# A change to a kernel

A Trainium2 kernel in Tile. Each change is traced through the code before it is run; then its result is given, and at the end why.

## The inputs

The reference program's inputs, by name, type and shape:

~~~text
x: float32 [625, 1024]
src: int32 [20000]
dst: int32 [20000]
edge_type_2: int32 [20000]
L0_gnn_ln_weight: float32 [1024]
L0_gnn_W_rel: float32 [2, 1024, 286]
L0_gnn_W_root: float32 [1024, 286]
L0_gnn_conv_bias: float32 [286]
L0_gnn_wo_weight: float32 [286, 1024]
L0_ffn_rW: float32 [1024, 8]
L0_ffn_rb: float32 [8]
L0_ffn_W1: float32 [8, 1024, 256]
L0_ffn_b1: float32 [8, 256]
L0_ffn_W2: float32 [8, 256, 1024]
L0_ffn_b2: float32 [8, 1024]
L0_ffn_sW1: float32 [2, 1024, 256]
L0_ffn_sb1: float32 [2, 256]
L0_ffn_sW2: float32 [2, 256, 1024]
L0_ffn_sb2: float32 [2, 1024]
~~~

## The kernel

This version passes the check below.

~~~python
from contextlib import ExitStack
import concourse.bass as bass
import concourse.tile as tile
from concourse import mybir
from concourse._compat import with_exitstack
from concourse.masks import make_identity
F32 = mybir.dt.float32
F32R = mybir.dt.float32r
F16 = mybir.dt.float16
I32 = mybir.dt.int32
AF = mybir.ActivationFunctionType
ALU = mybir.AluOpType
AX = mybir.AxisListType
N = 625
NP = 626
D = 1024
E = 20000
R = 2
F = 286
FP = 288
H = 256
NE = 8
NS = 2
TP = 125
NT = N // TP
KD = D // 128
HK = H // 128
LN_EPS = 1e-5
T5_EPS = 1e-6
EP = 125
EC = E // EP
ER = EC // 2
SH = 313
SPLIT = 2048.0
ROUND = 1.5 * 2.0**23
CB = 8
NB = EC // CB
WIN = 63
BASE_STEP = 31
BASE_0 = -14
DVE_BLOCKS = ()
EARLY = 12
KEYS = R * N
DK = R * TP
RANKS = (1, 5, 2, 6, 3, 7, 4, 0)
CAPS = (2, 1, 2, 1, 2, 1, 2, 3)
CT0 = [sum(CAPS[:k]) for k in range(NE + 1)]
T0 = CT0[NE]
LATE = 128 * CT0[NE - 1]
XT = 5
NTILE = T0 + XT
UNITS = []
for _k in range(NE):
    for _a in range(0, CAPS[_k], 2):
        UNITS.append((_k, CT0[_k] + _a, min(2, CAPS[_k] - _a)))
FM = F - 256
ST = 96
def block_base(b):
    return BASE_STEP * b + BASE_0
@with_exitstack
def gnn_ffn_kernel(
    ctx: ExitStack,
    tc: tile.TileContext,
    x: bass.AP,
    src: bass.AP,
    dst: bass.AP,
    edge_type: bass.AP,
    ln_w: bass.AP,
    W_rel: bass.AP,
    W_root: bass.AP,
    conv_bias: bass.AP,
    wo: bass.AP,
    rW: bass.AP,
    rb: bass.AP,
    W1: bass.AP,
    b1: bass.AP,
    W2: bass.AP,
    b2: bass.AP,
    sW1: bass.AP,
    sb1: bass.AP,
    sW2: bass.AP,
    sb2: bass.AP,
    out: bass.AP,
):
    nc = tc.nc
    const = ctx.enter_context(tc.tile_pool(name="const", bufs=1))
    small = ctx.enter_context(tc.tile_pool(name="small", bufs=3))
    mem = ctx.enter_context(tc.tile_pool(name="mem", bufs=1))
    dram = ctx.enter_context(tc.tile_pool(name="dram", bufs=1, space=bass.MemoryType.DRAM))
    psum = ctx.enter_context(tc.tile_pool(name="psum", bufs=1, space=bass.MemoryType.PSUM))
    gnn = ExitStack()
    gmem = gnn.enter_context(tc.tile_pool(name="gmem", bufs=1))
    early = ExitStack()
    emem = early.enter_context(tc.tile_pool(name="emem", bufs=1))
    proj = ExitStack()
    pmem = proj.enter_context(tc.tile_pool(name="pmem", bufs=1, side="right"))
    def ps(tag, name):
        return psum.tile([128, 512], F32, tag=tag, name=name, bufs={"mm": 3, "ct": 3, "cb": 2}[tag])
    def column_pair(name):
        return [mem.tile([128, KD, NP], F32R, tag=f"col{i}", name=f"{name}{i}") for i in range(2)]
    def row_tile(shape, dtype, name):
        return mem.tile(shape, dtype, tag="row", name=name, bufs=5)
    def pair_tile(shape, dtype, name):
        return mem.tile(shape, dtype, tag="pair", name=name, bufs=2)
    def bcast_rows(v, parts):
        return bass.AP(tensor=v.tensor, offset=v.offset, ap=[[0, parts], [1, v.shape[0]]])
    def mm3(o, a, b, start, stop):
        nc.tensor.matmul(o, a[0], b[0], start=start, stop=False)
        nc.tensor.matmul(o, a[0], b[1], start=False, stop=False)
        nc.tensor.matmul(o, a[1], b[0], start=False, stop=stop)
    def low_part(lo, value, hi):
        nc.vector.tensor_tensor(lo, value, hi.bitcast(F32), op=ALU.subtract)
    xh = mem.tile([TP, NT, D], F32, name="xh")
    root = gmem.tile([TP, NT, 256 + ST], F32, name="root")
    lnw = root.rearrange("p t f -> p (t f)")[:, :D]
    wraw = {}
    def load_x(*tiles):
        for t in tiles:
            nc.sync.dma_start(xh[:, t, :], x[t * TP : (t + 1) * TP, :])
    def load_wg(r):
        v = (W_rel[r] if r < R else W_root).rearrange("(q k) f -> q k f", k=KD)
        if r < R:
            w = pair_tile([128, KD, F], F32, f"wgr_{r}")
            wraw[r] = [w[:, : KD // 2], w[:, KD // 2 :]]
        else:
            wraw[r] = [row_tile([128, KD // 2, F], F32, f"wgr_{r}_{i}") for i in range(2)]
        for i in range(2):
            nc.sync.dma_start(wraw[r][i], v[:, i * KD // 2 : (i + 1) * KD // 2])
    load_x(0)
    nc.scalar.dma_start(lnw, bcast_rows(ln_w, TP))
    load_wg(0)
    load_x(1, 2)
    hns = {0: row_tile([TP, KD, 128], F32, "hn_0")}
    ei = row_tile([ER, 3, 2, EP], I32, "ei")
    for i, v in enumerate((dst, edge_type, src)):
        nc.sync.dma_start(ei[:, i], v.rearrange("(h r p) -> r h p", h=2, p=EP))
    load_x(3, 4)
    load_wg(1)
    iota = const.tile([128, SH + 1], F16, name="iota")
    nc.gpsimd.iota(iota, pattern=[[1, SH + 1]], base=0, channel_multiplier=0,
                   allow_small_or_imprecise_dtypes=True)
    ident = const.tile([128, 128], F32, name="ident")
    make_identity(nc, ident)
    steps = const.tile([128, 2, 128], F16, name="steps")
    nc.vector.tensor_sub(steps[:, 1, :127], ident[:, 1:], ident[:, :127])
    nc.vector.tensor_scalar(steps[:, 0, :127], steps[:, 1, :127], 0.5, None, op0=ALU.mult)
    ones16 = const.tile([TP, 128], F16, name="ones16")
    nc.gpsimd.memset(ones16, 1.0)
    blk = const.tile([ER, 2], I32, name="blk")
    nc.gpsimd.iota(blk, pattern=[[ER, 2]], base=0, channel_multiplier=1)
    base2 = const.tile([ER, 2], F32, name="base2")
    nc.vector.tensor_scalar(blk, blk, 3, None, op0=ALU.arith_shift_right)
    nc.vector.tensor_scalar(base2, blk, 2.0 * BASE_STEP, 2.0 * BASE_0 - 0.5, op0=ALU.mult, op1=ALU.add)
    eT = emem.tile([EP, 3, EC], F32, name="eT")
    nkey, srcm, sval = eT[:, 0], eT[:, 1], eT[:, 2]
    def edges():
        ef = row_tile([ER, 3, 2, EP], F32, "ef")
        tmp = emem.tile([ER, 2, EP], F32, name="etmp")
        nc.vector.scalar_tensor_tensor(ef[:, 0], ei[:, 0], 2.0, ei[:, 1], op0=ALU.mult, op1=ALU.add)
        nc.vector.scalar_tensor_tensor(tmp, ei[:, 1], -1.0, ei[:, 1], op0=ALU.add, op1=ALU.mult)
        nc.vector.tensor_scalar(tmp, tmp, 0.0, 8192.0, op0=ALU.not_equal, op1=ALU.mult)
        nc.vector.tensor_add(ef[:, 0], ef[:, 0], tmp)
        for h in range(2):
            nc.vector.tensor_scalar(ef[:, 0, h], ef[:, 0, h], -1.0, base2[:, h : h + 1], op0=ALU.mult, op1=ALU.add)
        nc.vector.tensor_scalar(tmp, ei[:, 2], SH - 0.5, None, op0=ALU.is_gt)
        nc.vector.scalar_tensor_tensor(ef[:, 1], tmp, -float(SH), ei[:, 2], op0=ALU.mult, op1=ALU.add)
        nc.vector.tensor_scalar(ef[:, 2], tmp, SPLIT - 1.0, 1.0, op0=ALU.mult, op1=ALU.add)
        p = ps("mm", "p_edges")
        pv = p[:EP, : 3 * EC].rearrange("p (q h r) -> p q h r", q=3, h=2)
        for q in range(3):
            for h in range(2):
                nc.tensor.transpose(pv[:, q, h, :], ef[:, q, h, :], ident[:ER, :ER])
        nc.vector.tensor_copy(eT, p[:EP, : 3 * EC].rearrange("p (q c) -> p q c", q=3))
    ok = const.tile([TP, 1], F32, name="ok")
    n_far = const.tile([1, 1], I32, name="n_far")
    def outside():
        far = emem.tile([EP, EC + 1], F32, name="far")
        nc.vector.tensor_scalar(far[:, :EC], nkey, float(WIN), None, op0=ALU.add)
        nc.vector.tensor_mul(far[:, :EC], far[:, :EC], far[:, :EC])
        nc.vector.tensor_scalar(far[:, :EC], far[:, :EC], float(WIN) ** 2, None, op0=ALU.is_gt)
        nc.vector.tensor_reduce(far[:, EC:], far[:, :EC], axis=AX.X, op=ALU.add)
        far16 = emem.tile([EP, 1], F16, name="far16")
        nc.vector.tensor_copy(far16, far[:, EC:])
        p = ps("mm", "p_far")
        nc.tensor.matmul(p[:TP, :1], ones16[:, :TP], far16, start=True, stop=True)
        nc.vector.tensor_copy(n_far, p[:1, :1])
        nc.vector.tensor_scalar(ok, p[:TP, :1], 0.5, None, op0=ALU.is_lt)
    cb = emem.tile([TP, F], F32, name="cb")
    nc.scalar.dma_start(cb, bcast_rows(conv_bias, TP))
    rb_t = const.tile([TP, NE], F32, name="rb_t")
    nc.scalar.dma_start(rb_t, bcast_rows(rb, TP))
    rw_t = emem.tile([128, KD, NE], F32, name="rw_t")
    nc.scalar.dma_start(rw_t, rW.rearrange("(q k) e -> q k e", k=KD))
    NB1 = NS + NE
    vec = emem.tile([NB1, H], F32, name="vec")
    nc.scalar.dma_start(vec[:NS], sb1)
    nc.scalar.dma_start(vec[NS:], b1)
    def rsqrt(a, name):
        n = a.shape[-1]
        c = small.tile([TP, 3, 2 * NT], F32, tag="rsq", name=name)
        r, q, o = (c[:, i, :n] for i in range(3))
        nc.scalar.activation(r, a, AF.Ln)
        nc.scalar.activation(r, r, AF.Exp, scale=-0.5)
        nc.vector.tensor_mul(q, r, a)
        nc.vector.tensor_mul(q, q, r)
        nc.vector.tensor_scalar(q, q, -0.5, 1.5, op0=ALU.mult, op1=ALU.add)
        nc.vector.tensor_mul(o, r, q)
        return o
    def stats(row, mv, name):
        st = small.tile([TP, 2, 6], F32, tag="st", name=name + "s")
        for s in range(2):
            nc.vector.bn_stats(st[:, s, :], row[:, s * 512 : (s + 1) * 512])
        nc.vector.bn_aggr(mv, st.rearrange("p a b -> p (a b)"))
    def grouped(row):
        return row.rearrange("p (q k) -> p k q", k=KD)
    mvs = small.tile([TP, NT, 2], F32, name="mvs", bufs=1)
    rows = small.tile([TP, 3, NT], F32, name="rows", bufs=1)
    rstd, one, shift = (rows[:, i] for i in range(3))
    def center(t):
        stats(xh[:, t, :], mvs[:, t], f"ln1_{t}")
        if t not in hns:
            hns[t] = row_tile([TP, KD, 128], F32, f"hn_{t}")
        nc.vector.scalar_tensor_tensor(hns[t], grouped(xh[:, t, :]), mvs[:, t, :1], grouped(lnw),
                                       op0=ALU.subtract, op1=ALU.mult)
    def scales(t0, t1):
        n, name = t1 - t0, f"ln1_{t0}"
        mean, var = mvs[:, t0:t1, 0], mvs[:, t0:t1, 1]
        a = small.tile([TP, 2 * NT], F32, tag="nrm", name=name + "a")
        nc.vector.tensor_scalar(a[:, :n], var, 1.0 + T5_EPS, T5_EPS * LN_EPS, op0=ALU.mult, op1=ALU.add)
        nc.vector.tensor_scalar(a[:, n : 2 * n], var, LN_EPS, None, op0=ALU.add)
        r = rsqrt(a[:, : 2 * n], name + "r")
        nc.vector.tensor_copy(rstd[:, t0:t1], r[:, :n])
        nc.vector.tensor_scalar(one[:, t0:t1], r[:, n : 2 * n], 1.0, None, op0=ALU.add)
        nc.vector.scalar_tensor_tensor(shift[:, t0:t1], mean, -1.0, r[:, n : 2 * n], op0=ALU.mult, op1=ALU.mult)
    def to_columns(t, row, col, tags):
        for g in range(2):
            p = ps(tags[g], f"p_t{g}_{t}")
            pv = p[:, : 4 * TP].rearrange("p (k n) -> p k n", k=4)
            for k in range(4):
                nc.tensor.transpose(pv[:, k, :], row[:, 4 * g + k, :], ident[:TP, :TP])
            o = [c[:, 4 * g : 4 * g + 4, t * TP : (t + 1) * TP] for c in col]
            nc.scalar.copy(o[0], pv)
            low_part(o[1], pv, o[0])
    wg = {}
    def split_wg(r):
        hi = pmem.tile([128, KD, F], F32R, tag=f"wgh{r}", name=f"wgh_{r}")
        lo = pmem.tile([128, KD, F], F32R, tag=f"wgl{r}", name=f"wgl_{r}")
        for i in range(2):
            k = slice(i * KD // 2, (i + 1) * KD // 2)
            nc.scalar.copy(hi[:, k], wraw[r][i])
            low_part(lo[:, k], wraw[r][i], hi[:, k])
        wg[r] = (hi, lo)
    def project(m, r):
        p = ps("mm", f"p_proj_{m}_{r}")
        o = p[:TP, :F]
        rng = slice(m * TP, (m + 1) * TP)
        for k in range(KD):
            mm3(o, [c[:, k, rng] for c in nT], [c[:, k, :] for c in wg[r]], k == 0, k == KD - 1)
        scale = rstd[:, m : m + 1]
        if r < R:
            nc.scalar.activation(P[0][:, m, r, :F], o, AF.Copy, scale=scale)
            nc.vector.scalar_tensor_tensor(P[1][:, m, r, :F], o, scale, P[0][:, m, r, :F].bitcast(F32),
                                           op0=ALU.mult, op1=ALU.subtract)
        else:
            nc.scalar.activation(root[:, m, :F], o, AF.Copy, scale=scale)
            nc.gpsimd.tensor_add(root[:, m, :F], root[:, m, :F], cb)
    U = {}
    def count_block(b):
        p = ps("cb", f"p_cnt_{b}")
        for j in range(CB):
            c = b * CB + j
            oh_k = emem.tile([EP, 128], F16, tag="oh_k", name=f"ohk_{c}", bufs=8)
            if b in DVE_BLOCKS:
                nc.vector.tensor_scalar(oh_k, iota[:EP, :128], nkey[:, c : c + 1], 0.0, op0=ALU.add, op1=ALU.is_gt)
            else:
                nc.scalar.activation(oh_k, iota[:EP, :128], AF.Sign, bias=nkey[:, c : c + 1])
            oh_s = emem.tile([EP, SH + 1], F16, tag="oh_s", name=f"ohs_{c}", bufs=8)
            nc.vector.tensor_scalar(oh_s, iota[:EP, : SH + 1], srcm[:, c : c + 1], sval[:, c : c + 1],
                                    op0=ALU.is_equal, op1=ALU.mult)
            nc.tensor.matmul(p[:, : SH + 1], oh_k, oh_s, start=(j == 0), stop=(j == CB - 1))
        u = emem.tile([128, 2 * SH], F16, tag="U", name=f"U_{b}", bufs=5)
        t = emem.tile([128, SH], F32, tag="Ut", name=f"Ut_{b}", bufs=2)
        nc.scalar.activation(t, p[:, :SH], AF.Copy, scale=1.0 / SPLIT, bias=ROUND)
        nc.scalar.activation(u[:, SH:], t, AF.Copy, bias=-ROUND)
        last = nc.vector.scalar_tensor_tensor(u[:, :SH], u[:, SH:], -SPLIT, p[:, :SH], op0=ALU.mult, op1=ALU.add)
        U[b] = u
        return last.ins
    def block_keys(b):
        lo = R * block_base(b)
        return lo, lo + R * WIN
    CT = {}
    def blocks_of(d):
        return [b for b in range(NB) if block_keys(b)[0] < DK * (d + 1) and block_keys(b)[1] > DK * d]
    def source_major(d):
        pc = [ps("ct", f"p_ct_{d}_{i}") for i in range(3)]
        for n, b in enumerate(blocks_of(d)):
            k0, k1 = block_keys(b)
            a, z = max(k0, DK * d), min(k1, DK * (d + 1))
            for m in range(NT):
                at = 256 * (m % 2) + a - DK * d
                nc.tensor.matmul(pc[m // 2][:TP, at : at + z - a], U[b][:, m * TP : (m + 1) * TP],
                                 steps[:, int(b in DVE_BLOCKS), a - k0 : z - k0], start=(n == 0 and m % 2 == 0),
                                 stop=(b == blocks_of(d)[-1]), skip_group_check=True)
        ct = row_tile([TP, NT, R, TP], F32R, f"ct_{d}")
        for i in range(3):
            w = 2 if i < 2 else 1
            pv = pc[i][:TP].rearrange("p (m c) -> p m c", m=2)[:, :w, :DK].rearrange(
                "p m (n r) -> p m r n", r=R)
            nc.scalar.activation(ct[:, 2 * i : 2 * i + w], pv, AF.Copy, scale=ok)
        CT[d] = ct
    def means(d, r, p):
        o = root[:, d, :F]
        inv = small.tile([TP, 2], F32, tag="inv", name=f"inv_{d}_{r}")
        nc.vector.tensor_scalar(inv[:, 0:1], p[:TP, F : F + 1], 1.0, None, op0=ALU.max)
        nc.vector.reciprocal(inv[:, 1:2], inv[:, 0:1])
        nc.vector.scalar_tensor_tensor(o, p[:TP, :F], inv[:, 1:2], o, op0=ALU.mult, op1=ALU.add)
    def aggregate(d):
        for r in range(R):
            p = ps("mm", f"p_agg_{d}_{r}")
            for m in range(NT):
                for i in range(2):
                    nc.tensor.matmul(p[:TP, :FP], CT[d][:, m, r, :], P[i][:, m, r, :],
                                     start=(m == 0 and i == 0), stop=(m == NT - 1 and i == 1))
            means(d, r, p)
    def stack3(row, at, n, name):
        hi = small.tile([TP, 32], F32R, tag="hi3", name=name)
        v = row[:, at : at + n]
        nc.vector.tensor_copy(hi[:, :n], v)
        low = row[:, at + 64 : at + 64 + n]
        nc.vector.tensor_sub(low, v, hi[:, :n].bitcast(F32))
        nc.vector.tensor_copy(row[:, at : at + 64].rearrange("p (a b) -> p a b", a=2)[:, :, :n],
                              hi[:, :n].bitcast(F32)[:, None, :].to_broadcast([TP, 2, n]))
    def elu(d):
        z = root[:, d, :F]
        e = gmem.tile([TP, F], F32, tag="elu", name=f"elu_{d}", bufs=2)
        nc.vector.tensor_scalar(e, z, 0.0, None, op0=ALU.min)
        nc.scalar.activation(e, e, AF.Exp)
        nc.vector.scalar_tensor_tensor(z, e, -1.0, z, op0=ALU.add, op1=ALU.max)
        stack3(root[:, d, :], 256, FM + 1, f"elhi_{d}")
    def general():
        cols = [mem.tile([128, KD * NP], F32, tag=f"col{i}", name=f"gen{i}") for i in range(2)]
        C32 = [cols[0][:TP, m * KEYS : (m + 1) * KEYS] for m in range(NT - 1)] + [cols[1][:TP, :KEYS]]
        P32 = cols[1][:TP, KEYS : KEYS + NT * R * FP].rearrange("p (m r f) -> p m r f", m=NT, r=R)
        aux = pmem.tile([TP, 2 * EC], F32, tag="wgh0", name="gen_aux")
        srcf, gkey = aux[:, :EC], aux[:, EC:]
        giota = pmem.tile([TP, KEYS], F16, tag="wgh1", name="giota")
        step = 418
        goh = pmem.tile([EP, 2, N + 1 + step], F16, tag="wgh2", name="goh")
        nc.gpsimd.iota(giota, pattern=[[1, KEYS]], base=0, channel_multiplier=0,
                       allow_small_or_imprecise_dtypes=True)
        nc.vector.tensor_scalar(srcf, sval, 1.5, float(SH), op0=ALU.is_gt, op1=ALU.mult)
        nc.vector.tensor_add(srcf, srcf, srcm)
        for b in range(NB):
            cs = slice(b * CB, (b + 1) * CB)
            nc.vector.tensor_scalar(gkey[:, cs], nkey[:, cs], -1.0, float(R * block_base(b)) - 0.5,
                                    op0=ALU.mult, op1=ALU.add)
        nc.vector.tensor_tensor(P32, P[0].bitcast(F32), P[1].bitcast(F32), op=ALU.add)
        for c0 in range(0, KEYS, step):
            cn = min(step, KEYS - c0)
            accs = [ps("ct", f"g_{c0}_{m}") if m < 3 else ps("cb", f"g_{c0}_{m}") for m in range(NT)]
            for c in range(EC):
                oh_s, oh_k = goh[:, c % 2, :N], goh[:, c % 2, N + 1 :]
                nc.vector.tensor_scalar(oh_s, giota[:EP, :N], srcf[:, c : c + 1], None, op0=ALU.is_equal)
                nc.vector.tensor_scalar(oh_k[:, :cn], giota[:EP, c0 : c0 + cn], gkey[:, c : c + 1], None,
                                        op0=ALU.is_equal)
                for m in range(NT):
                    nc.tensor.matmul(accs[m][:TP, :cn], oh_s[:, m * TP : (m + 1) * TP], oh_k[:, :cn],
                                     start=(c == 0), stop=(c == EC - 1))
            for m in range(NT):
                nc.vector.tensor_copy(C32[m][:, c0 : c0 + cn], accs[m][:TP, :cn])
        for d in range(NT):
            for r in range(R):
                p = ps("mm", f"g_agg_{d}_{r}")
                for m in range(NT):
                    lhs = C32[m][:, d * DK : (d + 1) * DK].rearrange("p (n r) -> p r n", r=R)[:, r, :]
                    nc.tensor.matmul(p[:TP, :FP], lhs, P32[:, m, r, :], start=(m == 0), stop=(m == NT - 1))
                means(d, r, p)
    bT = const.tile([128, HK, NB1], F32, name="bT")
    def transpose_b1():
        p = ps("mm", "p_vec")
        for t in range(HK):
            nc.tensor.transpose(p[:, t * NB1 : (t + 1) * NB1], vec[:, t * 128 : (t + 1) * 128],
                                ident[:NB1, :NB1])
        nc.vector.tensor_copy(bT, p[:, : HK * NB1].rearrange("p (t e) -> p t e", t=HK))
    ysc = dram.tile([NTILE * 128, D], F32, name="ysc")
    def fill_further():
        at, end = T0 * 128, NTILE * 128
        while at < end:
            n = min(N, end - at)
            nc.sync.dma_start(ysc[at : at + n, :], x[:n, :])
            at += n
    rws = const.tile([128, KD, 2 * NE], F32R, name="rws")
    def split_router():
        nc.vector.tensor_copy(rws[:, :, :NE], rw_t)
        low_part(rws[:, :, NE:], rw_t, rws[:, :, :NE])
    nc.scalar.preload_act_table_set("natural_log_exp_and_others")
    nT = column_pair("nT")
    def columns_of_norm(t):
        center(t)
        to_columns(t, hns[t], nT, ("mm", "ct"))
    P = {}
    def place_projections():
        for i in range(2):
            P[i] = pair_tile([TP, NT, R, FP], F32R, f"P{i}")
        nc.gpsimd.memset(P[0][:, :, :, F:].bitcast(F32), 0.0)
        nc.gpsimd.memset(P[0][:, :, :, F : F + 1].bitcast(F32), 1.0)
        nc.gpsimd.memset(P[1][:, :, :, F:].bitcast(F32), 0.0)
    ready = [blocks_of(d)[-1] for d in range(NT)]
    columns_of_norm(0)
    split_wg(0)
    columns_of_norm(1)
    scales(0, 2)
    columns_of_norm(2)
    columns_of_norm(3)
    edges()
    columns_of_norm(4)
    load_wg(2)
    split_wg(1)
    place_projections()
    scales(2, NT)
    nc.gpsimd.memset(root[:, :, F:], 0.0)
    nc.vector.tensor_copy(root[:, :, F], shift)
    units = [(m, r) for r in range(R + 1) for m in range(NT)]
    blocks = list(range(NB))
    def next_block():
        b = blocks.pop(0)
        count_block(b)
        if b in ready:
            source_major(ready.index(b))
    for n in range(EARLY):
        if n == 1:
            outside()
            transpose_b1()
            split_router()
        if n == 2:
            split_wg(2)
        for _ in range(max(1, -(-len(units) // (EARLY - n)))):
            if units:
                project(*units.pop(0))
        next_block()
    far_reg = nc.values_load(n_far[:1, :1], min_val=0, max_val=E)
    with tc.If(far_reg > 0):
        general()
    proj.close()
    ws = ctx.enter_context(tc.tile_pool(name="ws", bufs=1, side="right"))
    wsp = [ctx.enter_context(tc.tile_pool(name="wsp0", bufs=1, side="right"))]
    raws, pairs, splits = [], {}, [0]
    def raw_tile(name):
        return ws.tile([128, 2 * D], F32, tag="raw", name=name, bufs=3)
    w1_of = lambda v: v.rearrange("p (k t q) -> p k t q", k=KD, t=HK)
    w2_of = lambda v: v.rearrange("p (t d) -> p t d", t=HK)
    def split(raw, name, shape):
        i = splits[0] % 3
        splits[0] += 1
        v = wsp[min(i, 1)].tile([128, 2, 2 * D], F32R, tag=f"split{i}", name=name)
        for c in (slice(0, D), slice(D, 2 * D)):
            nc.scalar.copy(v[:, 0, c], raw[:, c])
            low_part(v[:, 1, c], raw[:, c], v[:, 0, c])
        return shape(v[:, 0]), shape(v[:, 1])
    wor = raw_tile("wor")
    nc.sync.dma_start(wor.rearrange("p (t m) -> p t m", t=2), wo[:256].rearrange("(t p) m -> p t m", p=128))
    wos = row_tile([ST, D], F32, "wos")
    for g in range(3):
        nc.gpsimd.memset(wos[32 * g : 32 * g + 32], 0.0 if g == 1 else 1.0)
        nc.sync.dma_start(wos[32 * g : 32 * g + FM], wo[256:])
    def load_static(w, name):
        raw = raw_tile(name)
        if "w1" in name:
            nc.sync.dma_start(raw, w.rearrange("(p k) h -> p (k h)", p=128))
        else:
            nc.sync.dma_start(w2_of(raw), w.rearrange("(t p) d -> p t d", p=128))
        raws.append((raw, name))
    load_static(sW1[0], "s1w1")
    wo_hi, wo_lo = split(wor, "wo", w2_of)
    wo_st = gmem.tile([ST, D], F32R, name="wo_st")
    nc.scalar.copy(wo_st, wos)
    low_part(wo_st[32:64], wos[32:64], wo_st[32:64])
    load_static(sW1[1], "s2w1")
    load_static(sW2[0], "s1w2")
    def split_next():
        raw, name = raws.pop(0)
        pairs[name] = split(raw, name, w1_of if "w1" in name else w2_of)
    eTs = {}
    def columns_of_elu(d):
        p = ps("ct", f"p_elT_{d}")
        pv = p[:, : 3 * TP].rearrange("p (k n) -> p k n", k=3)
        for k in range(3):
            n = 128 if k < 2 else ST
            nc.tensor.transpose(pv[:n, k, :], root[:, d, 128 * k : 128 * k + n], ident[:TP, :TP])
        hi = gmem.tile([128, 3, TP], F32R, tag="eTh", name=f"eTh_{d}", bufs=2)
        lo = gmem.tile([128, 2, TP], F32R, tag="eTl", name=f"eTl_{d}", bufs=2)
        nc.scalar.copy(hi[:, :2], pv[:, :2])
        nc.scalar.copy(hi[:ST, 2], pv[:ST, 2])
        low_part(lo, pv[:, :2], hi[:, :2])
        eTs[d] = (hi, lo)
    h2s = {}
    h2d = dram.tile([N, D], F32, name="h2d")
    def output_proj(d):
        hi, lo = eTs[d]
        for s in range(2):
            cols = slice(s * 512, (s + 1) * 512)
            p = ps("mm", f"p_y_{d}_{s}")
            for k in range(2):
                mm3(p[:TP, :], [hi[:, k, :], lo[:, k, :]], [wo_hi[:, k, cols], wo_lo[:, k, cols]], k == 0, False)
            nc.tensor.matmul(p[:TP, :], hi[:ST, 2, :], wo_st[:, cols], start=False, stop=True)
            nc.vector.scalar_tensor_tensor(xh[:, d, cols], xh[:, d, cols], one[:, d : d + 1], p[:TP, :],
                                           op0=ALU.mult, op1=ALU.add)
        mv = small.tile([TP, 2], F32, tag="mv2", name=f"mv2_{d}")
        stats(xh[:, d, :], mv, f"ln2_{d}")
        mean, var = mv[:, :1], mv[:, 1:]
        a = small.tile([TP, 1], F32, tag="va", name=f"va_{d}")
        nc.vector.tensor_scalar(a, var, LN_EPS, None, op0=ALU.add)
        rstd = rsqrt(a, f"ln2_{d}r")
        nb = small.tile([TP, 1], F32, tag="nb2", name=f"nb2_{d}")
        nc.vector.scalar_tensor_tensor(nb, mean, -1.0, rstd, op0=ALU.mult, op1=ALU.mult)
        h2 = row_tile([TP, KD, 128], F32, f"h2_{d}")
        nc.scalar.activation(h2, grouped(xh[:, d, :]), AF.Identity, scale=rstd, bias=nb)
        nc.sync.dma_start(h2d[d * TP : (d + 1) * TP, :], h2.rearrange("p k q -> p (k q)"))
        h2s[d] = h2
    h2T = column_pair("h2T")
    for c in h2T:
        nc.gpsimd.memset(c[:, :, N:].bitcast(F32), 0.0)
    gates = const.tile([TP, NT, NE], F32, name="gates")
    def gate(d0, d1):
        n = (d1 - d0) * TP + (d1 - d0) % 2
        p = ps("ct", f"p_gate_{d0}")
        for k in range(KD):
            for i in range(2):
                nc.tensor.matmul(p[: 2 * NE, :n], rws[:, k, :], h2T[i][:, k, d0 * TP : d0 * TP + n],
                                 start=(k == 0 and i == 0), stop=(k == KD - 1 and i == 1))
        g = gmem.tile([2 * NE, 2 * TP], F32, tag="gT", name=f"gT_{d0}")
        nc.scalar.copy(g[:, :n], p[: 2 * NE, :n])
        p = ps("ct", f"p_gateT_{d0}")
        for d in range(d0, d1):
            o = p[:TP, (d - d0) * 2 * NE : (d - d0 + 1) * 2 * NE]
            nc.tensor.transpose(o, g[:, (d - d0) * TP : (d - d0 + 1) * TP], ident[: 2 * NE, : 2 * NE])
        for d in range(d0, d1):
            o = p[:TP, (d - d0) * 2 * NE : (d - d0 + 1) * 2 * NE]
            nc.vector.tensor_add(gates[:, d], o[:, :NE], rb_t)
            nc.vector.tensor_add(gates[:, d], gates[:, d], o[:, NE:])
            order_gates(d)
        n = d1 - d0
        top = small.tile([TP, 2], F32, tag="top", name=f"top_{d0}")[:, :n]
        nc.vector.tensor_reduce(top, gates[:, d0:d1], axis=AX.X, op=ALU.max)
        nc.vector.tensor_sub(ex[:, d0:d1], gates[:, d0:d1], top[:, :, None].to_broadcast([TP, n, NE]))
        return nc.scalar.activation(ex[:, d0:d1], ex[:, d0:d1], AF.Exp).ins
    lower = const.tile([128, NE, NE], F32, name="lower")
    nc.gpsimd.iota(lower, pattern=[[1, NE], [-1, NE]], base=0, channel_multiplier=0,
                   allow_small_or_imprecise_dtypes=True)
    nc.vector.tensor_scalar(lower, lower, 0.0, None, op0=ALU.is_gt)
    order = const.tile([TP, NT, NE], F32, name="order")
    ex = const.tile([TP, NT, NE], F32, name="ex")
    sel16 = const.tile([TP, NT, NE], F16, name="sel16")
    def order_gates(d):
        full = [TP, NE, NE]
        t = gmem.tile([TP, 2, NE, NE], F32, tag="order", name=f"order_{d}")
        other = gates[:, d, None, :].to_broadcast(full)
        own = gates[:, d, :, None].to_broadcast(full)
        nc.vector.tensor_tensor(t[:, 0], other, own, op=ALU.is_equal)
        nc.vector.tensor_tensor(t[:, 1], other, own, op=ALU.is_gt)
        nc.vector.tensor_mul(t[:, 0], t[:, 0], lower[:TP])
        nc.vector.tensor_add(t[:, 1], t[:, 1], t[:, 0])
        nc.vector.tensor_reduce(order[:, d], t[:, 1], axis=AX.X, op=ALU.add)
        nc.vector.tensor_scalar(sel16[:, d], order[:, d], 1.5, None, op0=ALU.is_lt)
    for s in range(NT + 2):
        if s < NT:
            while len(CT) <= s:
                next_block()
            aggregate(s)
            elu(s)
        if 0 < s <= NT:
            columns_of_elu(s - 1)
            output_proj(s - 1)
        if blocks:
            next_block()
        if not blocks and len(wsp) == 1:
            early.close()
            wsp.append(ctx.enter_context(tc.tile_pool(name="wsp1", bufs=1, side="right")))
        if len(wsp) > 1 and splits[0] < 3:
            split_next()
        if 1 < s:
            to_columns(s - 2, h2s[s - 2], h2T, ("ct", "ct"))
        if s in (3, 5, 6):
            softened = gate(s - 3 if s < 6 else 4, s - 1)
    gnn.close()
    ffn = ctx.enter_context(tc.tile_pool(name="ffn", bufs=1))
    def fi(shape, name):
        return ffn.tile(shape, F32, name=name)
    def counted(name, pattern, mult=0, base=0, parts=128):
        t = ffn.tile([parts] + [n for _, n in pattern], F32, name=name)
        nc.gpsimd.iota(t, pattern=pattern, base=base, channel_multiplier=mult,
                       allow_small_or_imprecise_dtypes=True)
        return t
    FULL = [128, NE, NE]
    erow = counted("erow", [[1, NE]])
    pcol = counted("pcol", [[128, HK]], mult=1)
    tok = counted("tok", [[TP, NT]], mult=1, base=1)
    tri = ffn.tile([TP, TP], F16, name="tri")
    tri32 = ffn.tile([TP, TP], F32, tag="hf", name="tri32", bufs=2)
    nc.gpsimd.iota(tri32, pattern=[[1, TP]], base=0, channel_multiplier=-1, allow_small_or_imprecise_dtypes=True)
    nc.vector.tensor_scalar(tri, tri32, 0.0, None, op0=ALU.is_gt)
    table = fi([128, 3, NE], "table")
    capc = fi([128, NE], "capc")
    rrow = fi([128, NE], "rrow")
    for k in range(NE):
        nc.gpsimd.memset(rrow[:, k : k + 1], float(RANKS[k]))
        nc.gpsimd.memset(table[:, 0, k : k + 1], 128.0 * CAPS[k])
        nc.gpsimd.memset(table[:, 1, k : k + 1], 128.0 * CT0[k])
        nc.gpsimd.memset(capc[:, k : k + 1], (63.5 - 128.0 * CAPS[k]) / 128.0)
    slots = fi([TP, 2, NT], "slots")
    w2c = fi([TP, 2, NT], "w2c")
    sidx = ffn.tile([TP, 4, NT], I32, name="sidx")
    wch = fi([TP, 4, NT], "wch")
    tidx = ffn.tile([128, NTILE], I32, name="tidx")
    widx = ffn.tile([128, 1 + HK, NE], I32, name="widx")
    xwidx = ffn.tile([128, 1 + HK, XT], I32, name="xwidx")
    n_x = ffn.tile([128, 1], I32, name="n_x")
    bk = fi([128, NE, HK], "bk")
    bx = fi([128, XT, HK], "bx")
    wst = {}
    def rows_of(idx, expert):
        nc.vector.tensor_scalar(idx[:, 0], expert, 128.0, pcol[:, :1], op0=ALU.mult, op1=ALU.add)
        for t in range(HK):
            nc.vector.tensor_scalar(idx[:, 1 + t], expert, float(H), pcol[:, t : t + 1], op0=ALU.mult, op1=ALU.add)
    def route():
        V = nc.vector
        t_a = ffn.tile([128, 1024], F32, tag="y", name="t_a", bufs=2)
        t_c = ffn.tile([128, 512], F32, tag="hT", name="t_c", bufs=2)
        def part(t, at, shape):
            n = 1
            for m in shape[1:]:
                n *= m
            v = t[: shape[0], at : at + n]
            names = "abcd"[: len(shape) - 1]
            return v.rearrange(f"p ({' '.join(names)}) -> p {' '.join(names)}",
                               **{c: m for c, m in zip(names, shape[1:])})
        wide = [TP, NT, NE]
        p = ps("cb", "p_pos")
        pn = p[:, NT * NE : (NT + 1) * NE]
        for d in range(NT):
            o = p[:TP, d * NE : (d + 1) * NE]
            for j in range(d):
                nc.tensor.matmul(o, ones16[:, :TP], sel16[:, j], start=(j == 0), stop=False, skip_group_check=True)
            nc.tensor.matmul(o, tri, sel16[:, d], start=(d == 0), stop=True, skip_group_check=True)
        for d in range(NT):
            nc.tensor.matmul(pn, ones16, sel16[:, d], start=(d == 0), stop=(d == NT - 1), skip_group_check=True)
        n8 = fi([128, 2, NE], "n8")
        V.tensor_copy(n8[:, 0], pn)
        V.tensor_copy(n8[:, 1], erow)
        size = fi([128, NE], "size")
        V.scalar_tensor_tensor(size, n8[:, 0], -float(NE), erow, op0=ALU.mult, op1=ALU.add)
        t64 = part(t_a, 960, FULL)
        V.tensor_tensor(t64, size[:, None, :].to_broadcast(FULL), size[:, :, None].to_broadcast(FULL), op=ALU.is_lt)
        rank8 = fi([128, NE], "rank8")
        V.tensor_reduce(rank8, t64, axis=AX.X, op=ALU.add)
        onto = fi(FULL, "onto")
        V.tensor_tensor(onto, rank8[:, :, None].to_broadcast(FULL), rrow[:, None, :].to_broadcast(FULL),
                        op=ALU.is_equal)
        ranked = onto.rearrange("p e k -> p k e")
        t128 = part(t_a, 640, [128, 2, NE, NE])
        nk = fi([128, 2, NE], "nk")
        for i in range(2):
            V.tensor_mul(t128[:, i], ranked, n8[:, i, None, :].to_broadcast(FULL))
        V.tensor_reduce(nk, t128, axis=AX.X, op=ALU.add)
        rows_of(widx, nk[:, 1])
        xt = fi([128, NE], "xt")
        V.scalar_tensor_tensor(xt, nk[:, 0], 1.0 / 128.0, capc, op0=ALU.mult, op1=ALU.add)
        V.tensor_scalar(xt, xt, ROUND, -ROUND, op0=ALU.add, op1=ALU.add)
        V.tensor_scalar(xt, xt, 0.0, None, op0=ALU.max)
        V.tensor_mul(t64, lower, xt[:, None, :].to_broadcast(FULL))
        xb = fi([128, NE], "xb")
        V.tensor_reduce(xb, t64, axis=AX.X, op=ALU.add)
        V.scalar_tensor_tensor(table[:, 2], xb, 128.0, table[:, 0], op0=ALU.mult, op1=ALU.subtract)
        V.tensor_sub(table[:, 2], table[:, 2], table[:, 1])
        V.tensor_scalar(table[:, 2], table[:, 2], 128.0 * T0, None, op0=ALU.add)
        t192 = part(t_a, 768, [128, 3, NE, NE])
        for i in range(3):
            V.tensor_mul(t192[:, i], onto, table[:, i, None, :].to_broadcast(FULL))
        tab = fi([128, 3, NE], "tab")
        V.tensor_reduce(tab, t192, axis=AX.X, op=ALU.add)
        slot = fi(wide, "slot")
        ext = fi(wide, "ext")
        pos = p[:TP, : NT * NE].rearrange("p (d e) -> p d e", d=NT)
        V.tensor_tensor(ext, pos, tab[:TP, 0, None, :].to_broadcast(wide), op=ALU.is_ge)
        V.tensor_mul(ext, ext, tab[:TP, 2, None, :].to_broadcast(wide))
        V.tensor_tensor(slot, pos, tab[:TP, 1, None, :].to_broadcast(wide), op=ALU.add)
        V.tensor_add(slot, slot, ext)
        pick = fi([TP, 2, NT, NE], "pick")
        tsl = fi([TP, 2, NT, NE], "tsl")
        for c in range(2):
            V.tensor_scalar(pick[:, c], order, float(c), None, op0=ALU.is_equal)
            V.tensor_mul(tsl[:, c], pick[:, c], slot)
        sl = fi([TP, 2, NT], "sl")
        V.tensor_reduce(sl, tsl, axis=AX.X, op=ALU.add)
        V.tensor_copy(slots, sl)
        sq = fi([TP, 2, NT], "sq")
        V.tensor_scalar(sq, sl, 1.0 / 128.0, -63.5 / 128.0, op0=ALU.mult, op1=ALU.add)
        V.tensor_scalar(sq, sq, ROUND, -ROUND, op0=ALU.add, op1=ALU.add)
        V.scalar_tensor_tensor(sl, sq, -128.0, sl, op0=ALU.mult, op1=ALU.add)
        at = ffn.tile([TP, 2, NT, 128], F16, tag="hT", name="at", bufs=2)
        tile_of = part(t_c, 128, [TP, 2, NT, NTILE])
        tile16 = ffn.tile([TP, 2, NT, NTILE], F16, name="tile16")
        for c in range(2):
            s1, s2 = [TP, NT, 128], [TP, NT, NTILE]
            V.tensor_tensor(at[:, c], iota[:TP, None, :128].to_broadcast(s1), sl[:, c, :, None].to_broadcast(s1),
                            op=ALU.is_equal)
            V.tensor_tensor(tile_of[:, c], iota[:TP, None, :NTILE].to_broadcast(s2),
                            sq[:, c, :, None].to_broadcast(s2), op=ALU.is_equal)
            V.tensor_mul(tile16[:, c], tile_of[:, c], tok[:TP, :, None].to_broadcast(s2))
        pt = ps("cb", "p_tidx")
        for c in range(2):
            for d in range(NT):
                nc.tensor.matmul(pt[:, :NTILE], at[:, c, d], tile16[:, c, d], start=(c == 0 and d == 0),
                                 stop=(c == 1 and d == NT - 1))
        V.tensor_scalar(tidx, pt[:, :NTILE], -1.0, 0.0, op0=ALU.add, op1=ALU.max)
        V.tensor_mul(ex, ex, sel16)
        tot = fi([TP, 2, NT], "tot")
        V.tensor_reduce(tot[:, 0], ex, axis=AX.X, op=ALU.add)
        V.reciprocal(tot[:, 1], tot[:, 0])
        w = row_tile([TP, NT, ST], F32, "w")
        nc.gpsimd.memset(w, 0.0)
        V.memset(w[:, :, :NS], 1.0)
        V.tensor_mul(ex, ex, tot[:, 1, :, None].to_broadcast(wide))
        V.tensor_scalar(w[:, :, NS : NS + NE], ex, float(NS), None, op0=ALU.mult)
        for c in range(2):
            V.tensor_mul(tsl[:, c], pick[:, c], ex)
        V.tensor_reduce(w2c, tsl, axis=AX.X, op=ALU.add)
        for d in range(NT):
            stack3(w[:, d, :], 0, NS + NE, f"whi_{d}")
        wst[0] = w
        bcast = [128, NE, HK, NE]
        tb = part(t_c, 0, bcast)
        for t in range(HK):
            V.tensor_mul(tb[:, :, t], ranked, bT[:, t, None, NS:].to_broadcast(FULL))
        V.tensor_reduce(bk, tb, axis=AX.X, op=ALU.add)
        xi = fi([128, NE], "xi")
        V.tensor_add(xi, xb, xt)
        V.tensor_copy(n_x, xi[:, NE - 1 :])
        xs = [128, XT, NE]
        t1, t2 = fi(xs, "xt1"), fi(xs, "xt2")
        tiles = erow[:, :XT, None].to_broadcast(xs)
        V.tensor_tensor(t1, xb[:, None, :].to_broadcast(xs), tiles, op=ALU.is_le)
        V.tensor_tensor(t2, xi[:, None, :].to_broadcast(xs), tiles, op=ALU.is_gt)
        V.tensor_mul(t1, t1, t2)
        V.tensor_mul(t2, t1, nk[:, 1, None, :].to_broadcast(xs))
        xe = fi([128, XT], "xe")
        V.tensor_reduce(xe, t2, axis=AX.X, op=ALU.add)
        rows_of(xwidx, xe)
        for t in range(HK):
            V.tensor_mul(t2, t1, bk[:, None, :, t].to_broadcast(xs))
            V.tensor_reduce(bx[:, :, t], t2, axis=AX.X, op=ALU.add)
    def order_picks():
        V = nc.vector
        v = fi([TP, 6, NT], "picks")
        low, high, first, other, t1, t2 = (v[:, i] for i in range(6))
        V.tensor_tensor(low, slots[:, 0], slots[:, 1], op=ALU.min)
        V.tensor_tensor(high, slots[:, 0], slots[:, 1], op=ALU.max)
        V.tensor_tensor(first, slots[:, 0], slots[:, 1], op=ALU.is_lt)
        V.tensor_scalar(other, first, -1.0, 1.0, op0=ALU.mult, op1=ALU.add)
        for i, s, end in ((0, low, LATE), (1, high, T0 * 128)):
            V.tensor_mul(t1, first, w2c[:, i])
            V.tensor_mul(t2, other, w2c[:, 1 - i])
            V.tensor_add(t1, t1, t2)
            V.scalar_tensor_tensor(wch[:, 2 + i], s, float(end) - 0.5, t1, op0=ALU.is_gt, op1=ALU.mult)
            V.tensor_sub(wch[:, i], t1, wch[:, 2 + i])
            V.tensor_scalar(sidx[:, i], s, float(end - 1), None, op0=ALU.min)
            V.tensor_copy(sidx[:, 2 + i], s)
    def output_biases():
        v = pair_tile([ST, D + NP], F32R, "bias")
        b2x, wT = v[:, :D], v[:, D : D + N]
        nc.scalar.copy(b2x, b2r)
        low_part(b2x[32:64], b2r[32:64], b2x[32:64])
        for a, b in ((0, 3), (3, NT)):
            p = ps("mm", f"p_wT_{a}")
            for d in range(a, b):
                nc.tensor.transpose(p[:ST, (d - a) * TP : (d - a + 1) * TP], wst[0][:, d, :], ident[:TP, :TP])
            nc.vector.tensor_copy(wT[:, a * TP : b * TP], p[:ST, : (b - a) * TP])
        return b2x, wT
    W1v = W1.rearrange("e (p k) h -> (e p) (k h)", p=128)
    W2v = W2.rearrange("e h d -> (e h) d")
    def gather(o, table, idx):
        nc.gpsimd.indirect_dma_start(out=o, out_offset=None, in_=table,
                                     in_offset=bass.IndirectOffsetOnAxis(ap=idx, axis=0))
    def gather_w1(raw, idx, k):
        gather(raw, W1v, idx[:, 0, k : k + 1])
    def gather_w2(raw, idx, k):
        for t in range(HK):
            gather(raw[:, t * D : (t + 1) * D], W2v, idx[:, 1 + t, k : k + 1])
    def load_ranked(k, j):
        name = f"w{j + 1}_{k}"
        raw = raw_tile(name)
        (gather_w2 if j else gather_w1)(raw, widx, k)
        raws.append((raw, name))
    CUTS = ((0, 314), (314, NP))
    def hidden_tile(name):
        return ffn.tile([128, 314], F32, tag="hf", name=name, bufs=2)
    def shared_in(i, cut):
        w1 = pairs[f"s{i + 1}w1"]
        a, z = CUTS[cut]
        for t in range(HK):
            p = ps("mm", f"p_h_{i}_{t}_{a}")
            for k in range(KD):
                mm3(p[:, : z - a], [c[:, k, t, :] for c in w1], [c[:, k, a:z] for c in h2T], k == 0, k == KD - 1)
            hf = hidden_tile(f"hs_{i}_{t}_{a}")
            with tc.issue_after(softened):
                nc.scalar.activation(hf[:, : z - a], p[:, : z - a], AF.Gelu, bias=bT[:, t, i : i + 1])
            nc.vector.tensor_copy(shs[i][:, 0, t, a:z], hf[:, : z - a])
            low_part(shs[i][:, 1, t, a:z], hf[:, : z - a], shs[i][:, 0, t, a:z])
    xgs, xgTs, hTs = {}, {}, {}
    def fetch(u):
        _, t0, n = UNITS[u]
        xgs[u] = []
        for i in range(n):
            xg = row_tile([128, D], F32, f"xg_{u}_{i}")
            gather(xg, h2d, tidx[:, t0 + i : t0 + i + 1])
            xgs[u].append(xg)
    def turn(u, tiles):
        c = mem.tile([128, 2 * KD * 256], F32R, tag=f"col{turns[0] % 2}", name=f"xgT_{u}")
        turns[0] += 1
        if len(tiles) > 1:
            xgT = c.rearrange("p (j k n) -> p j k n", j=2, k=KD)
        else:
            xgT = c[:, : 2 * KD * 128].rearrange("p (k j n) -> p j k n", j=2, k=KD)
        for i, xg in enumerate(tiles):
            for g in range(2):
                p = ps("cb", f"p_xg_{u}_{i}_{g}")
                pv = p.rearrange("p (k n) -> p k n", k=4)
                for k in range(4):
                    nc.tensor.transpose(pv[:, k, :], xg[:, (4 * g + k) * 128 : (4 * g + k + 1) * 128], ident)
                o = [xgT[:, j, 4 * g : 4 * g + 4, i * 128 : (i + 1) * 128] for j in range(2)]
                nc.scalar.copy(o[0], pv)
                low_part(o[1], pv, o[0])
        return xgT
    turns = [0]
    def hidden(u, w1, xgT, n, bias):
        hT = ffn.tile([128, 2, HK, 256], F32R, tag="hT", name=f"hT_{u}", bufs=2)
        for t in range(HK):
            p = ps("mm", f"p_h_{u}_{t}")
            hf = hidden_tile(f"hf_{u}_{t}")[:, :n]
            if n > 128:
                for k in range(KD):
                    mm3(p[:, :n], [c[:, k, t, :] for c in w1], [xgT[:, j, k, :] for j in range(2)],
                        k == 0, k == KD - 1)
                pre = p[:, :n]
            else:
                for k in range(KD):
                    for i in range(2):
                        nc.tensor.matmul(p[:, : 2 * n], w1[i][:, k, t, :], xgT[:, :, k, :],
                                         start=(k == 0 and i == 0), stop=(k == KD - 1 and i == 1))
                nc.scalar.copy(hf, p[:, n : 2 * n])
                nc.vector.tensor_add(hf, hf, p[:, :n])
                pre = hf
            nc.scalar.activation(hf, pre, AF.Gelu, bias=bias[:, t : t + 1])
            nc.vector.tensor_copy(hT[:, 0, t, :n], hf)
            low_part(hT[:, 1, t, :n], hf, hT[:, 0, t, :n])
        return hT
    def results(u, w2, hT, t0, n):
        for i in range(n):
            y = ffn.tile([128, D], F32, tag="y", name=f"y_{u}_{i}", bufs=2)
            rng = slice(i * 128, (i + 1) * 128)
            for s in range(2):
                cols = slice(s * 512, (s + 1) * 512)
                p = ps("ct", f"p_o_{u}_{i}_{s}")
                for k in range(HK):
                    mm3(p, [hT[:, j, k, rng] for j in range(2)], [c[:, k, cols] for c in w2], k == 0, k == HK - 1)
                nc.scalar.copy(y[:, cols], p)
            at = (t0 + i) * 128
            nc.sync.dma_start(ysc[at : at + 128, :], y)
    def first_layer(u):
        k, _, n = UNITS[u]
        hTs[u] = hidden(u, pairs[f"w1_{k}"], xgTs.pop(u), n * 128, bk[:, k])
    def second_layer(u):
        k, t0, n = UNITS[u]
        results(u, pairs[f"w2_{k}"], hTs.pop(u), t0, n)
    stream = [(0, 0), (1, 0), (0, 1)]
    for k in range(NE - 1):
        stream += [(k + 2, 0), (k + 1, 1)]
    def load_next():
        if stream:
            k, j = stream.pop(0)
            if k < NE:
                load_ranked(k, j)
            else:
                load_static(sW2[1], "s2w2")
    def shared_out(d, i, bias):
        rng = slice(d * TP, (d + 1) * TP)
        w2 = pairs[f"s{i + 1}w2"]
        for s in range(2):
            cols = slice(s * 512, (s + 1) * 512)
            p = ps("ct" if (2 * d + s) % 2 else "mm", f"p_s_{i}_{d}_{s}")
            for k in range(HK):
                mm3(p[:TP, :], [shs[i][:, j, k, rng] for j in range(2)], [c[:, k, cols] for c in w2],
                    k == 0, k == HK - 1 and not bias)
            if bias:
                nc.tensor.matmul(p[:TP, :], bias[1][:, rng], bias[0][:, cols], start=False, stop=True)
            nc.vector.scalar_tensor_tensor(xh[:, d, cols], p[:TP, :], 1.0 / NS, xh[:, d, cols],
                                           op0=ALU.mult, op1=ALU.add)
    split_next()
    route()
    b2r = row_tile([ST, D], F32, "b2r")
    nc.gpsimd.memset(b2r, 0.0)
    for g in range(3):
        nc.scalar.dma_start(b2r[32 * g : 32 * g + NS], sb2)
        nc.scalar.dma_start(b2r[32 * g + NS : 32 * g + NS + NE], b2)
    for _ in range(3):
        load_next()
    fetch(0)
    fetch(1)
    shs = [pair_tile([128, 2, HK, NP], F32R, f"hT_{i}") for i in range(NS)]
    shared_in(0, 0)
    shared_in(1, 0)
    shared_in(0, 1)
    split_next()
    load_next()
    shared_in(1, 1)
    split_next()
    load_next()
    xgTs[0] = turn(0, xgs.pop(0))
    for d in range(NT):
        shared_out(d, 0, None)
    split_next()
    order_picks()
    bias = output_biases()
    ygs = {}
    def collect(d, c):
        yg = row_tile([TP, D], F32, f"yg_{d}_{c}")
        gather(yg, ysc[: (LATE, T0 * 128, NTILE * 128, NTILE * 128)[c]], sidx[:, c, d : d + 1])
        ygs[d, c] = yg
    def combine(d, c):
        nc.vector.scalar_tensor_tensor(xh[:, d, :], ygs.pop((d, c)), wch[:, c, d : d + 1], xh[:, d, :],
                                       op0=ALU.mult, op1=ALU.add)
    def store(d):
        nc.sync.dma_start(out[d * TP : (d + 1) * TP, :], xh[:, d, :])
    last_of = {k: max(u for u in range(len(UNITS)) if UNITS[u][0] == k) for k in range(NE)}
    NU = len(UNITS)
    for u in range(NU + 1):
        if u < NU:
            first_layer(u)
        if u + 1 < NU:
            xgTs[u + 1] = turn(u + 1, xgs.pop(u + 1))
        if u < NU and u == last_of[UNITS[u][0]] and UNITS[u][0] + 1 < NE:
            split_next()
            load_next()
        if u + 2 < NU:
            fetch(u + 2)
        if u:
            second_layer(u - 1)
            if u - 1 == last_of[UNITS[u - 1][0]] and UNITS[u - 1][0] + 1 < NE:
                split_next()
                load_next()
        if u == NU - 1:
            for d in range(NT):
                collect(d, 0)
            for d in range(NT):
                combine(d, 0)
    for d in range(NT):
        shared_out(d, 1, bias)
    for d in range(NT):
        collect(d, 1)
    for d in range(NT):
        combine(d, 1)
        store(d)
    x_reg = nc.values_load(n_x[:1, :1], min_val=0, max_val=XT)
    def further(i):
        raw = raw_tile(f"xw1_{i}")
        gather_w1(raw, xwidx, i)
        xg = row_tile([128, D], F32, f"xxg_{i}")
        gather(xg, h2d, tidx[:, T0 + i : T0 + i + 1])
        w1 = split(raw, f"xw1_{i}", w1_of)
        hT = hidden(f"x{i}", w1, turn(f"x{i}", [xg]), 128, bx[:, i])
        raw = raw_tile(f"xw2_{i}")
        gather_w2(raw, xwidx, i)
        results(f"x{i}", split(raw, f"xw2_{i}", w2_of), hT, T0 + i, 1)
        if i + 1 < XT:
            with tc.If(x_reg > i + 1):
                further(i + 1)
    with tc.If(x_reg > 0):
        fill_further()
        further(0)
        for d in range(NT):
            for c in range(2, 4):
                collect(d, c)
                combine(d, c)
            store(d)
_INS = [
    "x", "src", "dst", "edge_type_2", "L0_gnn_ln_weight", "L0_gnn_W_rel", "L0_gnn_W_root",
    "L0_gnn_conv_bias", "L0_gnn_wo_weight", "L0_ffn_rW", "L0_ffn_rb", "L0_ffn_W1", "L0_ffn_b1",
    "L0_ffn_W2", "L0_ffn_b2", "L0_ffn_sW1", "L0_ffn_sb1", "L0_ffn_sW2", "L0_ffn_sb2",
]
_OUTS = [((N, D), "float32")]
def kernel(**inputs):
    import numpy as _np
    import concourse.bacc as _bacc
    import concourse.tile as _tile
    from concourse import mybir as _mybir
    from concourse.bass_utils import run_bass_kernel_spmd as _run
    nc = _bacc.Bacc("TRN2", target_bir_lowering=False, num_devices=1)
    arrays, args = {}, []
    for name in _INS:
        a = _np.ascontiguousarray(inputs[name])
        arrays[f"in_{name}_dram"] = a
        args.append(nc.dram_tensor(f"in_{name}_dram", a.shape, _mybir.dt.from_np(a.dtype), kind="ExternalInput").ap())
    for i, (shape, dtype) in enumerate(_OUTS):
        dt = _mybir.dt.from_np(_np.dtype(dtype))
        args.append(nc.dram_tensor(f"out_{i}_dram", shape, dt, kind="ExternalOutput").ap())
    with _tile.TileContext(nc) as tc:
        gnn_ffn_kernel(tc, *args)
    r = _run(nc, [arrays], core_ids=[0])
    return r.results[0]["out_0_dram"]
~~~

## The check

Each version is built for the chip and then run in the instruction-level simulator with its race detector on. The run must end, and the outputs must be finite and agree with the reference within bounds. A version can fail by a data race, a semaphore race, a deadlock, NaN or inf, wrong values, a read of memory that it has not written, or a refusal by the build. The simulator fills memory that was never written with NaN and refuses most reads of bytes that still belong to an earlier tile. Tile gives a tile its slot at its first write; tiles of one tag take their slots in the order in which the code first writes them, while other ready work may be reordered; a deadlock over slots is found when the kernel is built.

## Change 1, to the kernel above

~~~diff
--- before.py
+++ after.py
@@ -130,7 +130,7 @@
     nc.scalar.dma_start(lnw, bcast_rows(ln_w, TP))
     load_wg(0)
     load_x(1, 2)
-    hns = {0: row_tile([TP, KD, 128], F32, "hn_0")}
+    hns = {t: row_tile([TP, KD, 128], F32, f"hn_{t}") for t in range(3)}
     ei = row_tile([ER, 3, 2, EP], I32, "ei")
     for i, v in enumerate((dst, edge_type, src)):
         nc.sync.dma_start(ei[:, i], v.rearrange("(h r p) -> r h p", h=2, p=EP))
@@ -220,8 +220,8 @@
         stats(xh[:, t, :], mvs[:, t], f"ln1_{t}")
         if t not in hns:
             hns[t] = row_tile([TP, KD, 128], F32, f"hn_{t}")
-        nc.vector.scalar_tensor_tensor(hns[t], grouped(xh[:, t, :]), mvs[:, t, :1], grouped(lnw),
-                                       op0=ALU.subtract, op1=ALU.mult)
+        return nc.vector.scalar_tensor_tensor(hns[t], grouped(xh[:, t, :]), mvs[:, t, :1], grouped(lnw),
+                                              op0=ALU.subtract, op1=ALU.mult).ins
     def scales(t0, t1):
         n, name = t1 - t0, f"ln1_{t0}"
         mean, var = mvs[:, t0:t1, 0], mvs[:, t0:t1, 1]
@@ -396,8 +396,9 @@
     nc.scalar.preload_act_table_set("natural_log_exp_and_others")
     nT = column_pair("nT")
     def columns_of_norm(t):
-        center(t)
+        centered = center(t)
         to_columns(t, hns[t], nT, ("mm", "ct"))
+        return centered
     P = {}
     def place_projections():
         for i in range(2):
@@ -406,21 +407,28 @@
         nc.gpsimd.memset(P[0][:, :, :, F : F + 1].bitcast(F32), 1.0)
         nc.gpsimd.memset(P[1][:, :, :, F:].bitcast(F32), 0.0)
     ready = [blocks_of(d)[-1] for d in range(NT)]
-    columns_of_norm(0)
-    split_wg(0)
+    units = [(m, r) for r in range(R + 1) for m in range(NT)]
+    def next_projections(n):
+        for _ in range(n):
+            if units:
+                project(*units.pop(0))
+    with tc.issue_after(columns_of_norm(0)):
+        split_wg(0)
     columns_of_norm(1)
     scales(0, 2)
+    place_projections()
+    next_projections(1)
     columns_of_norm(2)
+    next_projections(1)
     columns_of_norm(3)
+    next_projections(1)
+    columns_of_norm(4)
+    scales(2, NT)
     edges()
-    columns_of_norm(4)
     load_wg(2)
     split_wg(1)
-    place_projections()
-    scales(2, NT)
     nc.gpsimd.memset(root[:, :, F:], 0.0)
     nc.vector.tensor_copy(root[:, :, F], shift)
-    units = [(m, r) for r in range(R + 1) for m in range(NT)]
     blocks = list(range(NB))
     def next_block():
         b = blocks.pop(0)
@@ -434,9 +442,7 @@
             split_router()
         if n == 2:
             split_wg(2)
-        for _ in range(max(1, -(-len(units) // (EARLY - n)))):
-            if units:
-                project(*units.pop(0))
+        next_projections(-(-len(units) // (EARLY - n)))
         next_block()
     far_reg = nc.values_load(n_far[:1, :1], min_val=0, max_val=E)
     with tc.If(far_reg > 0):
~~~

### Trace

1. The hunks, in order.
- Hunk 1: the `tile()` calls for `hn_1` and `hn_2` (tag "row", bufs=5) move up beside `hn_0`. Shapes are unchanged.
- Hunk 2: `center` returns its VectorE instruction.
- Hunk 3: `columns_of_norm` passes that instruction on.
- Hunk 4: `units` moves up and `next_projections` is added. `split_wg(0)` gets `issue_after`. `place_projections()` (tag "pair", bufs=2, P0 and P1) moves before `split_wg(1)`. Three projections are placed between the norm columns. `scales(2, NT)` follows `columns_of_norm(4)`, and `edges()` follows that. It touches `rstd` (in `rows`), `P`, PSUM tag "mm", and the tags "pair" and "row".
- Hunk 5: the loop calls `next_projections` without the `max(1, ...)`.

2. Hunk 1. Slots come at the first write, so moving the `tile()` calls changes no slot order. `if t not in hns` still creates `hn_3` and `hn_4`. Closed.

3. Hunks 2 and 3. Only a return value is added; `.ins` is already used in `count_block`. No access changes.

4. `issue_after`. It adds a NoSync edge from the `low_part` instructions of `split_wg(0)` to `center(0)`, both on VectorE. `center(0)` needs `xh[:, 0]`, `lnw`, `mvs` and a row slot, none of which depends on `split_wg(0)`. The edge points backward in program order and closes no cycle.

5. The early projections, run by hand. `units` starts (0,0), (1,0), (2,0), (3,0), (4,0), (0,1) and so on.
- First call, after `scales(0, 2)`: `project(0, 0)` reads `nT[:, k, 0:125]`, written by `columns_of_norm(0)`; `wg[0]`, written by `split_wg(0)`; and `rstd[:, 0:1]`. `scales(0, 2)` writes `rstd[:, 0:2]`. All are written.
- Second call, after `columns_of_norm(2)`: `project(1, 0)` reads `nT` columns 125:250 and `rstd[:, 1:2]`. Both are written.
- Third call, after `columns_of_norm(3)`: `project(2, 0)` reads `nT` columns 250:375, written by `columns_of_norm(2)`, and `scale = rstd[:, 2:3]`.

6. Who writes `rstd[:, 2]` before that read? The only writer is `nc.vector.tensor_copy(rstd[:, t0:t1], r[:, :n])` in `scales`. `scales(0, 2)` covers columns 0 and 1. `scales(2, NT)` covers columns 2 to 4 and now stands two lines after the third `next_projections(1)`. In the passing version both `scales` calls preceded every projection. `rows` is a bufs=1 tile with its own tag, with no memset and no earlier tenant. Dependencies follow program order, so the activation `P[0][:, 2, 0, :F]` with `scale=rstd[:, 2:3]` and the following `scalar_tensor_tensor` precede the write, and the write waits for them as write-after-read. Both read four bytes per partition, at element 2 of `rows`, that nothing has written. The tile itself is allocated and partly written by `scales(0, 2)`. No earlier tile owns those bytes, so the refusal for bytes of an earlier tile does not apply and the NaN fill is what the read returns. `P[0][:, 2, 0, :286]` and `P[1][:, 2, 0, :286]` become NaN. Unit (2,0) is popped and never redone. `aggregate(d)` contracts `CT[d][:, 2, 0, :]` with these tiles for every d, and zero times NaN is NaN, so every `root` row would be touched. This holds on every schedule, provided the kernel builds.

7. Tag "pair", bufs=2, order of first writes.
- `wgr_0` is written by `load_wg(0)` and `wgr_1` by `load_wg(1)`. Both slots are full.
- P0 is first written by the memset in `place_projections` and needs a slot. `wgr_0` is released after `split_wg(0)`, which comes earlier. P0 gets it.
- P1 is first written by `nc.gpsimd.memset(P[1][:, :, :, F:]...)`. P0 lives until the last `aggregate`, which needs P1. So P1 must take the slot of `wgr_1`, released only after `split_wg(1)`.
- In the passing order `split_wg(1)` came before `place_projections()`. It now comes after three projections, `columns_of_norm(2..4)`, `scales(2, NT)`, `edges()` and `load_wg(2)`.

8. Does that inversion form a cycle, given that ready work may be reordered? `split_wg(1)` reads `wraw[1]`, loaded at the top, and writes `wgh_1` and `wgl_1` in `pmem`, each with its own tag and a free slot. It uses ScalarE copies and VectorE subtractions, no PSUM tile and no row tile. It has no `issue_after` edge; only `split_wg(0)` is inside that block. Nothing it needs waits on P1. While the P1 writes wait for a slot, the scheduler can run `split_wg(1)` ahead of them, release `wgr_1` and give P1 its slot. The tag order wgr_0, wgr_1, P0, P1 is kept. What waits meanwhile: the PSUM tiles `p_proj_*` of tag "mm" (bufs=3) stay held until the VectorE write into P1, which stalls later "mm" users, `p_t0_2` onward and `p_edges`. None of them feeds `split_wg(1)`. The GpSimd memset of P1 holds back nothing that `split_wg(1)` uses. On the printed lines the wait is breakable, so no deadlock follows. The scheduler's own priority code is not printed.

9. Tag "row", bufs=5, order of first writes: `ei`, `hn_0`, `hn_1`, `hn_2`, `hn_3`, `hn_4`, `ef`, `wgr_2_0`, `wgr_2_1`. The sixth, `hn_4`, needs a release: `hn_0` frees after its transposes. `ef` takes the slot of `hn_1`, and `ei` frees once `edges()` has read it. The `wgr_2` halves take slots freed by `hn_2` or `hn_3`. Those transposes need "mm" and "ct" slots, which free at the latest once step 8 resolves. No cycle arises here.

10. `lnw` aliases `root`. The early projections have r=0 and write only P. The writes `root[:, :, F:]` and `root[:, :, F]` still follow `center(4)` and `scales(2, NT)`, so `shift` is complete when copied. Closed by program order.

11. Hunk 5. After three early units, 12 remain and EARLY is 12. At n=0 the count is ceil(12/12)=1, at n=6 ceil(6/6)=1, at n=11 ceil(1/1)=1. All 12 are issued. Order: (3,0) at n=0, (4,0) at n=1, (0,1) at n=2 through (4,1) at n=6, then (0,2) at n=7. `wg[1]` exists before the loop, and `split_wg(2)` at n=2 precedes n=7. `rstd` columns 3 and 4 are written by then. The `row` slots of `wgr_2` free at n=2, ahead of the first `ct_0`. Space is unchanged, since no tile grows and no tag is added.

12. Weighing. The "pair" inversion of steps 7 and 8 would stop the build if it were a true cycle, but `split_wg(1)` depends on nothing behind P1, so it ranks as possible only. The read of `rstd[:, 2:3]` in `project(2, 0)` ahead of `scales(2, NT)` is certain on every schedule. It is an unwritten column of a live, partly written tile that had no earlier owner, so the expected symptom is NaN in P0 and P1, spreading through `aggregate` to the output. A report as a read of unwritten memory is the near alternative, and a slot deadlock at build the more distant one. The forecast is a failure by NaN.

Verdict before the run: it produces NaN or inf (chance of passing: 3 in 100).

### Result

The version read memory that it had not written, or went out of bounds.

~~~text
RuntimeError: Attempt to read data for sbuf tensor rows_129 (id: 28) accessed memory that's uninitialized
~~~

## Trying a fix

Step 6 found it: `rows_129` is the tile `rows`, and the uninitialized bytes are `rstd[:, 2:3]`, read by `project(2, 0)` before `scales(2, NT)`. The repair must scale column 2 before the third projection; a separate `scales(2, 3)` keeps that projection early.

~~~diff
--- before.py
+++ after.py
@@ -420,9 +420,10 @@
     next_projections(1)
     columns_of_norm(2)
+    scales(2, 3)
     next_projections(1)
     columns_of_norm(3)
     next_projections(1)
     columns_of_norm(4)
-    scales(2, NT)
+    scales(3, NT)
     edges()
     load_wg(2)
~~~

`center(2)` fills `mvs[:, 2]` before `scales(2, 3)` reads it, and column 2 is then written before `project(2, 0)`. `scales(3, NT)` completes columns 3 and 4 before `project(3, 0)` and the copy of `shift`. One more call takes tiles of tags "nrm" and "rsq", three buffers each, so no space is added. The "pair" inversion got past the build, but the altered schedule or a race hidden by the first fault remains a small risk. Chance of passing: 88 in 100.

The patched version passed the check.

The run confirms that `scales(2, 3)` ahead of the third projection clears the uninitialized read and that the build accepts the extra call; the patched version was not run on a chip. It cures the fault: column 2 is written before `project(2, 0)` reads it. All three early projections keep their places. What it gives up is one joint `scales` call for columns 2 to 4, now two calls.

## Why change 1 failed

The rule comes from the message: a read such as this one, of SBUF bytes never written, is refused, even in a partly written tile. In the passing kernel both `scales` calls preceded every `project`, which protected these lines.

The code settles the chip: source tile 2 of relation 0 would be scaled by leftover SBUF bytes and never recomputed (not run).

The trace in hindsight. The trace's verdict named NaN, but the run stopped at the unwritten read. Steps 5 and 6 found the real cause.

Step 6 is false in "the NaN fill is what the read returns": the simulator refused the read as uninitialized. Step 12 repeats it in "the expected symptom is NaN in P0 and P1" and ranked the true outcome second.

Step 8 rested on unprinted scheduler code. The result settles that doubt: the kernel built, so the "pair" inversion of steps 7 and 8 is no deadlock, and the patched version keeps that inversion and passes. Step 8 also overstates the stall in "`p_t0_2` onward": tag "mm" has three slots, and in the order of the code `p_t0_4` is the first tile that finds all three held by `p_proj_*` tiles.

To carry over. When a consumer such as `project` is moved earlier, list every slice it reads, down to the column of a per-tile statistic, and confirm that a write of that slice still precedes it. An engine read of an unwritten column in a partly written tile was refused here as uninitialized, not passed on as NaN.
